# Four-layer multimodal transformer: expert attention, media cross attention, gated memory fusion

A Trainium2 kernel in raw Bass, and a series of changes to it. Each change is traced through the code, then its result is given.

The activations of 2048 tokens stay in SBUF as `x_t`, features on partitions, and each phase works on four groups of 512 tokens through `over_groups`, which runs group 0 and then a loop over the other three. A phase allocates its buffers on its own `ExitStack` and opens one `nc.Block()` with a program per engine: matmuls and transposes on the tensor engine, activations on the scalar engine, reductions and elementwise work on the vector engine, memsets and some elementwise work on gpsimd. Named semaphores, wrapped in `Signal`, order the engines; `upto(g, n)` is the count after `n` steps of group `g`. `x_done` marks the last update of a group of `x_t`, and `group_start` makes an engine that calls it wait for the preceding group's update. Media attention takes its heads in the order of `media_head`, and the rows of `o["wo"]` are packed in that order.

## The inputs

The reference program's inputs, by name, type and shape:

~~~text
x: float32 [16, 128, 256]
ctx_1024: float32 [16, 128, 128]
pos_1xS: int32 [1, 128]
mask_BxS_ik0: int32 [16, 128]
mask_BxS2_bk0: bool [16, 128]
L0_xattn_ln_in_w: float32 [256]
L0_xattn_ln_post_attn_w: float32 [256]
L0_xattn_ln_post_cross_w: float32 [256]
L0_xattn_v_qkv: float32 [256, 768]
L0_xattn_l_qkv: float32 [256, 768]
L0_xattn_v_dense: float32 [256, 256]
L0_xattn_l_dense: float32 [256, 256]
L0_xattn_cq_w: float32 [256, 128]
L0_xattn_ckv_w: float32 [128, 256]
L0_xattn_cdense_w: float32 [128, 256]
L0_xattn_v_gate: float32 [256, 688]
L0_xattn_v_up: float32 [256, 688]
L0_xattn_v_down: float32 [688, 256]
L0_xattn_l_gate: float32 [256, 688]
L0_xattn_l_up: float32 [256, 688]
L0_xattn_l_down: float32 [688, 256]
L1_xattn_ln_q_g: float32 [256]
L1_xattn_ln_q_b: float32 [256]
L1_xattn_Wq: float32 [256, 1024]
L1_xattn_Wkv: float32 [128, 2048]
L1_xattn_Wo: float32 [1024, 256]
L1_xattn_attn_gate: float32 [1]
L1_xattn_ln_ff_g: float32 [256]
L1_xattn_ln_ff_b: float32 [256]
L1_xattn_W1: float32 [256, 1024]
L1_xattn_W2: float32 [1024, 256]
L1_xattn_ff_gate: float32 [1]
L2_xattn_W_mem: float32 [256, 128]
L2_xattn_W_gate: float32 [256, 512]
L2_xattn_b_gate: float32 [256]
L2_xattn_norm_w: float32 [256]
L3_xattn_W_mem: float32 [256, 128]
L3_xattn_W_gate: float32 [256, 512]
L3_xattn_b_gate: float32 [256]
L3_xattn_norm_w: float32 [256]
~~~

## The kernel

This version passes the check below. Parts that the changes do not touch are left out, as marked.

~~~python
from contextlib import ExitStack
import numpy as np
import concourse.bass as bass
from concourse import mybir
P = 128
BATCHES, SEQ, DIM, CTX = 16, 128, 256, 128
TOKENS = BATCHES * SEQ
GROUP = 4
GROUPS = BATCHES // GROUP
GT = GROUP * SEQ
FC = DIM // P
HEADS = 16
QUAD = 4
QUADS = GROUP * HEADS // QUAD
HD0, HD0C, HD1 = 16, 8, 64
MLP0, MLP1 = 688, 1024
MT = MLP0 // P
MREST = MLP0 - MT * P
HTILES = 2 * MT + 1
REST_AT = 64
HALF = HD0 // 2
SLOTS = 6
SLOT_PARTS = ((0, 0), (0, 1), (0, 2), (1, 0), (1, 1), (2, 0))
ROPE_BASE = 10000.0
EPS_RMS, EPS_LN = 1e-6, 1e-5
MASKED = -3.38e38
F32, BF16, I32, U8 = mybir.dt.float32, mybir.dt.bfloat16, mybir.dt.int32, mybir.dt.uint8
ALU = mybir.AluOpType
ACT = mybir.ActivationFunctionType
AX_X = mybir.AxisListType.X
def media_head(q, i):
    return 2 * QUAD * (q // 2) + q % 2 + 2 * i
class Signal:
    def __init__(self, sem):
        self.sem, self.start, self.total, self.per_group = sem, 0, 0, 0
    def block(self, per_group, groups=GROUPS, amount=1):
        self.start += self.total
        self.per_group, self.amount = per_group * amount, amount
        self.total = self.per_group * groups
    def upto(self, g, n):
        return g * self.per_group + (self.start + n * self.amount)
def over_groups(eng, body):
    body(0, True)
    with eng.Fori(1, GROUPS) as g:
        body(g, False)
# ... lines 46 to 48 left out
def persistent(nc, ctx, a, out):
    count = [0]
    def sb(name, shape, dt=F32, on=ctx):
        count[0] += 1
        return on.enter_context(nc.sbuf_tensor(f"{name}_{count[0]}", shape, dt))
    def signal(name):
        return Signal(ctx.enter_context(nc.semaphore(name)))
# ... lines 56 to 70 left out
    pair = [ctx.enter_context(nc.psum_tensor(f"pair{i}", [P, 2, GT], F32)) for i in range(4)]
# ... lines 72 to 139 left out
    for w, some in zip(w_ready, loads):
        w.block(len(some), groups=1, amount=16)
    def load_weights(eng, n):
        for dst, src in loads[n]:
            eng.dma_start(dst, src).then_inc(w_ready[n].sem, 16)
    def weights_there(eng, n):
        eng.wait_ge(w_ready[n].sem, w_ready[n].total)
    def tok(view, g):
        return view[..., bass.ds(g * GT, GT)]
    with ExitStack() as own:
        tt = sb("tt", [P, TOKENS], I32, own)
        is_one = sb("is_one", [P, BATCHES, SEQ], F32, own)
        keys = sb("keys", [1, TOKENS // 4], I32, own)
        pos_i = sb("pos_i", [P, SEQ], I32, own)
        pos_f = sb("pos_f", [P, SEQ], F32, own)
        pos_neg = sb("pos_neg", [P, SEQ], F32, own)
        onehot = sb("onehot", [P, SEQ], F32, own)
        consts = sb("consts", [P, 2 * P + 1], F32, own)
        raw_gates = sb("raw_gates", [P, 2], F32, own)
        s["setup_d"].block(15, 1)
        s["setup_p"].block(4, 1)
        s["setup_a"].block(1, 1)
        s["loaded"].block(9, 1, 16)
        s["proj_ready"].block(1, 1)
        with nc.Block() as block:
            @block.sync
            def _(eng):
                for dst, src in ((x_t[:], a["x"]), (tt[:], a["tt"].partition_broadcast(P)),
                                 (consts[:], a["consts"]), (ident[:], a["ident"]),
                                 (pos_i[:], a["pos"].partition_broadcast(P)), (keys[:], a["keys"]),
                                 (scales[:], a["scales"]), (raw_gates[:], a["gates"].partition_broadcast(P)),
                                 (causal[:], a["causal"])):
                    eng.dma_start(dst, src).then_inc(s["loaded"].sem, 16)
                load_weights(eng, 0)
                load_weights(eng, 1)
            @block.gpsimd
            def _(eng):
                eng.memset(mean_w[:], 1.0 / DIM).then_inc(s["setup_p"].sem, 1)
                eng.memset(ones_row[:], 1.0).then_inc(s["setup_p"].sem, 1)
                eng.memset(eps_cols[:, 0:1], EPS_RMS).then_inc(s["setup_p"].sem, 1)
                eng.memset(eps_cols[:, 1:2], EPS_LN).then_inc(s["setup_p"].sem, 1)
            @block.scalar
            def _(eng):
                eng.wait_ge(s["loaded"].sem, s["loaded"].total)
                eng.activation(gates[:], raw_gates[:], ACT.Tanh).then_inc(s["setup_a"].sem, 1)
            @block.vector
            def _(eng):
                done = [0]
                def step(ins):
                    done[0] += 1
                    ins.then_inc(s["setup_d"].sem, 1)
                    eng.wait_ge(s["setup_d"].sem, done[0])
                eng.wait_ge(s["loaded"].sem, s["loaded"].total)
                step(eng.tensor_copy(pos_f[:], pos_i[:]))
                step(eng.tensor_scalar(pos_neg[:], pos_f[:], 0.0, float(SEQ), ALU.is_lt, ALU.mult))
                step(eng.tensor_tensor(pos_f[:], pos_f[:], pos_neg[:], ALU.add))
                step(eng.tensor_scalar(pos_f[:], pos_f[:], 0.0, float(SEQ - 1), ALU.max, ALU.min))
                step(eng.tensor_scalar(onehot[:], pos_f[:], consts[:, 2 * P:2 * P + 1], None, ALU.is_equal))
                step(eng.tensor_copy(ident_b[:], ident[:]))
                step(eng.tensor_scalar(is_one[:].rearrange("p b n -> p (b n)"), tt[:], 1.0, None, ALU.is_equal))
                vis = expert[:, 0, :].rearrange("p (b n) -> p b n", n=SEQ)
                step(eng.tensor_tensor(vis[:, :, 0:SEQ - 1], is_one[:, :, 0:SEQ - 1], is_one[:, :, 1:SEQ], ALU.mult))
                step(eng.memset(vis[:, :, SEQ - 1:SEQ], 0.0))
                step(eng.tensor_scalar(expert[:, 1, :], expert[:, 0, :], -1.0, 1.0, ALU.mult, ALU.add))
                step(eng.tensor_copy(rest_mask[0:REST_AT, :], expert[0:REST_AT, 0, :]))
                step(eng.tensor_copy(rest_mask[REST_AT:P, :], expert[REST_AT:P, 1, :]))
                step(eng.tensor_scalar(key_bias[:], keys[:].bitcast(U8), -1.0, -MASKED, ALU.add, ALU.mult))
                eng.wait_ge(s["proj_ready"].sem, s["proj_ready"].upto(0, 1))
                tables = bank[0][:, 0:2 * SEQ].rearrange("p (a n) -> p a n", a=2)
                step(eng.tensor_scalar(rope[:, 0], tables, HD0 ** -0.5, None, ALU.mult))
                step(eng.tensor_copy(rope[:, 1], tables))
            @block.tensor
            def _(eng):
                eng.wait_ge(s["setup_d"].sem, 5)
                eng.matmul(bank[0][:, 0:SEQ], consts[:, 0:P], onehot[:], start=True, stop=True)
                eng.matmul(bank[0][:, SEQ:2 * SEQ], consts[:, P:2 * P], onehot[:], start=True,
                           stop=True).then_inc(s["proj_ready"].sem, 1)
    class Norm:
        def __init__(self, own, scale, bias=None, src=None):
            self.scale, self.bias, self.src = scale, bias, src
            self.eps_col = eps_cols[:, 0:1] if bias is None else eps_cols[:, 1:2]
# ... lines 221 to 249 left out
        def vector(self, eng, g):
# ... lines 251 to 259 left out
            for c in range(FC):
                src = self.centred[:, c, :] if self.bias is not None else self.x(g)[:, c]
                eng.scalar_tensor_tensor(out=self.xn[:, c, :], in0=src, scalar=scales[:, self.scale, c:c + 1],
                                         in1=self.rstd[:], op0=ALU.mult, op1=ALU.mult).then_inc(s["xn_ready"].sem, 1)
            if self.bias is not None:
                for c in range(FC):
                    eng.wait_ge(s["xn_ready"].sem, s["xn_ready"].upto(g, c + 1))
                    eng.tensor_scalar(self.xn[:, c, :], self.xn[:, c, :], scales[:, self.bias, c:c + 1], None,
                                      ALU.add).then_inc(s["xn_ready"].sem, 1)
        def there(self, eng, g):
            eng.wait_ge(s["xn_ready"].sem, s["xn_ready"].upto(g, s["xn_ready"].per_group))
    def product(eng, to, factors):
        for n, (w, x) in enumerate(factors):
            mm = eng.matmul(to, w, x, start=n == 0, stop=n == len(factors) - 1)
        return mm
    class Attention:
        def __init__(self, own, hd, score, bias, value, turns, after, post, head=None):
            self.head = head or (lambda q, i: q * QUAD + i)
            self.hd, self.score, self.bias, self.value = hd, score, bias, value
# ... lines 279 to 292 left out
        def tensor(self, eng, g):
            def post(j):
                eng.wait_ge(s["norm_ready"].sem, s["norm_ready"].upto(g, self.after * (j + 1)))
                if j >= 2:
# ... lines 297 to 301 left out
            for n in range(self.steps()):
# ... lines 303 to 308 left out
                        w, x = self.score(b, self.head(q, h))
                        mm = eng.matmul(s_pair[:, n % 2, h * SEQ:(h + 1) * SEQ], w, x, start=self.bias is no_bias,
                                        stop=True, skip_group_check=True)
                    mm.then_inc(s["scores_ready"].sem, 1)
                if n >= 3 and n - 3 < QUADS:
                    m = n - 3
                    eng.wait_ge(s["pt_ready"].sem, s["pt_ready"].upto(g, m + 1))
                    if m >= 2:
                        eng.wait_ge(s["norm_ready"].sem, s["norm_ready"].upto(g, m - 1))
                    b, q = divmod(m, HEADS // QUAD)
                    for h in range(QUAD):
                        mm = eng.matmul(c_pair[:, m % 2, h * (self.hd + 1):(h + 1) * (self.hd + 1)],
                                        self.pt[:, m % 3, h, :], self.value(b, self.head(q, h)), start=True, stop=True,
                                        skip_group_check=True)
                    mm.then_inc(s["ctx_ready"].sem, 1)
                if 1 <= n <= QUADS:
                    m = n - 1
                    eng.wait_ge(s["p_ready"].sem, s["p_ready"].upto(g, m + 1))
                    if m >= 2:
                        eng.wait_ge(s["pt_ready"].sem, s["pt_ready"].upto(g, m - 1))
                    for h in range(QUAD):
                        mm = eng.transpose(t_pair[:, m % 2, h * SEQ:(h + 1) * SEQ], self.p[:, m % 2, h, :], ident[:])
                    mm.then_inc(s["turned_ready"].sem, 1)
                if n >= 4 and (n - 4) < QUADS and (n - 4 + 1) % self.after == 0:
                    post((n - 4) // self.after)
# ... lines 334 to 342 left out
        def vector(self, eng, g):
            for n in range(self.steps()):
                if n < QUADS:
# ... lines 346 to 348 left out
                    eng.tensor_reduce(self.nmax[:, n % 2, :], s_pair[:, n % 2, :].rearrange("p (h k) -> p h k", h=QUAD),
                                      AX_X, ALU.max, negate=True).then_inc(s["max_ready"].sem, 1)
                if n >= 3 and n - 3 < QUADS:
                    m = n - 3
# ... lines 353 to 361 left out
                    eng.tensor_tensor(
                        self.ctx[:, j % 2, part * self.width:(part + 1) * self.width].rearrange("p (h d) -> p h d", h=QUAD),
                        c[:, :, 0:self.hd], self.recip[:, m % 2, :].unsqueeze(2).to_broadcast([P, QUAD, self.hd]),
                        ALU.mult).then_inc(s["norm_ready"].sem, 1)
                if 1 <= n <= QUADS:
                    m = n - 1
# ... lines 368 to 381 left out
    class Split:
# ... lines 383 to 388 left out
        def scalar(self, eng, g):
            for i, src in enumerate(self.srcs):
                self.src_there(eng, g, i)
                eng.activation(self.parts[i][:, 0], src[:], ACT.Copy).then_inc(s["hi_ready"].sem, 1)
                eng.wait_ge(s["res_ready"].sem, s["res_ready"].upto(g, i + 1))
                eng.activation(self.parts[i][:, 1], self.res[:], ACT.Copy).then_inc(s["mid_ready"].sem, 1)
        def vector(self, eng, g, i):
            if i:
# ... lines 397 to 411 left out
    def residual(eng, g, banks, ready, n):
        eng.wait_ge(ready.sem, ready.upto(g, n))
        for m in range(FC):
            xs = x_t[:, m, bass.ds(g * GT, GT)]
            eng.tensor_tensor(xs, xs, banks[m], ALU.add).then_inc(s["x_done"].sem, 1)
    def group_start(eng, g, first):
        if not first:
            eng.wait_ge(s["x_done"].sem, s["x_done"].upto(g, 0))
    def self_attention():
        with ExitStack() as own:
# ... lines 422 to 436 left out
            s["setup_p"].block(1, 1)
            split.src_there = lambda eng, g, i: eng.wait_ge(s["rot_ready"].sem, s["rot_ready"].upto(g, 2 * i + 2))
            def causal_bias(eng, g, to, b):
                eng.matmul(to, ident_b[:], causal[:].unsqueeze(1).to_broadcast([P, QUAD, SEQ]), start=True, stop=False,
                           skip_group_check=True)
            def post(eng, g, j):
                src = g_pair[:, j % 2, 0:FC * P].rearrange("p (c n) -> p c n", c=FC)
                for e in range(2):
# ... lines 445 to 452 left out
                def _(eng):
                    def body(g, first):
                        for i, stack in enumerate((q_stack, k_stack)):
                            split.wait_parts(eng, g, i)
                            for half in range(2):
                                stack_rows(eng, stack, split.parts[i][:, :, half, :], i, half * SLOTS * HALF, HALF)
                    over_groups(eng, body)
                @block.gpsimd
                def _(eng):
                    eng.memset(val[:], 1.0).then_inc(s["setup_p"].sem, 1)
                    def body(g, first):
                        norm.there(eng, g)
                        group_start(eng, g, first)
                        mask = tok(expert[:, 1, :], g).unsqueeze(1).to_broadcast([P, FC, GT])
                        eng.tensor_tensor(xe[:, 1], norm.xn[:], mask, ALU.mult).then_inc(s["xl_ready"].sem, 1)
                    over_groups(eng, body)
                @block.scalar
                def _(eng):
                    eng.wait_ge(s["setup_p"].sem, s["setup_p"].upto(0, 1))
                    def body(g, first):
                        group_start(eng, g, first)
                        norm.scalar(eng, g)
                        split.scalar(eng, g)
                        for b in range(1, GROUP, 2):
                            eng.wait_ge(s["v_ready"].sem, s["v_ready"].upto(g, b + 1))
                            eng.activation(val[:, b, :, 0:HD0], bank[4 + b][:, 0:DIM].rearrange("p (h d) -> p h d", h=HEADS),
                                           ACT.Copy).then_inc(s["v_out_a"].sem, 1)
                        att.scalar(eng, g)
                    over_groups(eng, body)
# ... lines 482 to 542 left out
    def cross_attention():
        with ExitStack() as own:
# ... lines 545 to 564 left out
            with nc.Block() as block:
                @block.sync
                def _(eng):
                    load_weights(eng, 2)
                    def body(g, first):
                        group_start(eng, g, first)
                        eng.dma_start(context[:], tok(a["ctx"], g)).then_inc(s["ctx_loaded"].sem, 16)
                        split.wait_parts(eng, g, 0)
                        for i in range(2):
                            stack_rows(eng, stack[:, i], split.parts[0][:, :, i, :], i, 0, HD0C)
                    over_groups(eng, body)
                @block.gpsimd
                def _(eng):
                    eng.memset(val[:], 1.0).then_inc(s["setup_p"].sem, 1)
                @block.scalar
                def _(eng):
                    eng.wait_ge(s["setup_p"].sem, s["setup_p"].upto(0, 1))
                    def body(g, first):
                        group_start(eng, g, first)
                        norm.scalar(eng, g)
                        eng.wait_ge(s["proj_ready"].sem, s["proj_ready"].upto(g, 1))
                        eng.activation(qk[:, 0], bank[0], ACT.Copy, scale=HD0C ** -0.5).then_inc(s["rot_ready"].sem, 1)
                        eng.wait_ge(s["proj_ready"].sem, s["proj_ready"].upto(g, 2))
                        eng.activation(qk[:, 1], bank[1], ACT.Copy).then_inc(s["rot_ready"].sem, 1)
                        split.scalar(eng, g)
                        for b in range(1, GROUP, 2):
                            eng.wait_ge(s["v_ready"].sem, s["v_ready"].upto(g, b + 1))
                            eng.activation(val[:, b, :, 0:HD0C], bank[2 + b][:, 0:P].rearrange("p (h d) -> p h d", h=HEADS),
                                           ACT.Copy).then_inc(s["v_out_a"].sem, 1)
                        att.scalar(eng, g)
                    over_groups(eng, body)
                @block.vector
                def _(eng):
                    eng.wait_ge(s["setup_p"].sem, s["setup_p"].upto(0, 1))
                    def body(g, first):
                        group_start(eng, g, first)
                        norm.vector(eng, g)
                        for b in range(0, GROUP, 2):
                            eng.wait_ge(s["v_ready"].sem, s["v_ready"].upto(g, b + 1))
                            eng.tensor_copy(val[:, b, :, 0:HD0C], bank[2 + b][:, 0:P].rearrange("p (h d) -> p h d", h=HEADS))\
                               .then_inc(s["v_out_d"].sem, 1)
                        split.vector(eng, g, 0)
                        att.vector(eng, g)
                        residual(eng, g, (bank[0], bank[1]), s["out_ready"], 1)
                    over_groups(eng, body)
# ... lines 610 to 632 left out
    def expert_mlp():
        with ExitStack() as own:
# ... lines 635 to 641 left out
            with nc.Block() as block:
                @block.sync
                def _(eng):
                    load_weights(eng, 3)
                @block.gpsimd
                def _(eng):
                    def body(g, first):
                        norm.there(eng, g)
                        group_start(eng, g, first)
                        mask = tok(expert[:, 1, :], g).unsqueeze(1).to_broadcast([P, FC, GT])
                        eng.tensor_tensor(xe[:, 1], norm.xn[:], mask, ALU.mult).then_inc(s["xl_ready"].sem, 1)
                    over_groups(eng, body)
                @block.scalar
                def _(eng):
                    def body(g, first):
                        group_start(eng, g, first)
                        norm.scalar(eng, g)
                        for t in range(HTILES):
                            eng.wait_ge(s["proj_ready"].sem, s["proj_ready"].upto(g, t + 1))
                            if t >= 2:
                                eng.wait_ge(s["hid_ready"].sem, s["hid_ready"].upto(g, t - 1))
                            eng.activation(act[:, t % 2], pair[t % 2][:, 0, :], ACT.Silu).then_inc(s["act_ready"].sem, 1)
                    over_groups(eng, body)
                @block.vector
                def _(eng):
                    def body(g, first):
                        group_start(eng, g, first)
                        norm.vector(eng, g)
                        norm.there(eng, g)
                        mask = tok(expert[:, 0, :], g).unsqueeze(1).to_broadcast([P, FC, GT])
                        eng.tensor_tensor(xe[:, 0], norm.xn[:], mask, ALU.mult).then_inc(s["xv_ready"].sem, 1)
                        for t in range(HTILES):
                            eng.wait_ge(s["act_ready"].sem, s["act_ready"].upto(g, t + 1))
                            if t >= 3:
                                eng.wait_ge(s["hid_free"].sem, s["hid_free"].upto(g, t - 2))
                            eng.tensor_tensor(hid[:, t % 3], act[:, t % 2], pair[t % 2][:, 1, :], ALU.mult)\
                               .then_inc(s["hid_ready"].sem, 1)
                        last = hid[:, (HTILES - 1) % 3]
                        eng.wait_ge(s["hid_ready"].sem, s["hid_ready"].upto(g, HTILES))
                        eng.tensor_tensor(last, last, tok(rest_mask[:], g), ALU.mult).then_inc(s["hid_ready"].sem, 1)
                        residual(eng, g, (bank[4], bank[5]), s["hid_free"], HTILES)
                    over_groups(eng, body)
                @block.tensor
                def _(eng):
                    weights_there(eng, 2)
                    def body(g, first):
                        group_start(eng, g, first)
                        norm.tensor(eng, g)
                        eng.wait_ge(s["xv_ready"].sem, s["xv_ready"].upto(g, 1))
                        eng.wait_ge(s["xl_ready"].sem, s["xl_ready"].upto(g, 1))
                        for t in range(HTILES + 1):
                            if t < HTILES:
# ... lines 694 to 703 left out
                                eng.wait_ge(s["hid_ready"].sem, s["hid_ready"].upto(g, HTILES + 1 if t == HTILES else t))
                                for m in range(FC):
                                    mm = eng.matmul(bank[4 + m], w_down[:, k, m * P:(m + 1) * P], hid[:, k % 3],
                                                    start=k == 0, stop=k == HTILES - 1)
                                mm.then_inc(s["hid_free"].sem, 1)
                    over_groups(eng, body)
    def media_attention():
        TILES = HEADS * HD1 // P
        VHALF = HEADS // 2
        with ExitStack() as own:
            norm = Norm(own, LNQ_G, LNQ_B)
            context = sb("context_m", [P, GT], F32, own)
            bias_row = sb("bias_row", [1, GT], BF16, own)
            q = sb("q_m", [P, TILES, GT], F32, own)
            k = sb("k_m", [P, TILES, GT], F32, own)
            val = sb("val_m", [P, GROUP, HEADS, HD1 + 1], F32, own)
            jobs = [("q", t) for t in range(TILES)] + [("k", t) for t in range(TILES)] + \
                   [("v", n) for n in range(2 * GROUP)]
            for n, c in (("proj_ready", len(jobs)), ("proj_out_d", len(jobs) // 2), ("proj_out_a", len(jobs) // 2),
                         ("back_out", QUADS), ("out_ready", 1), ("x_done", FC)):
                s[n].block(c)
            s["ctx_loaded"].block(1, amount=16)
            s["setup_p"].block(1, 1)
            s["xl_ready"].block(1)
            def key_mask(eng, g, to, b):
                row = bias_row[0:1, b * SEQ:(b + 1) * SEQ].unsqueeze(1).to_broadcast([1, QUAD, SEQ])
                eng.matmul(to, ones_row[:], row, start=True, stop=False, skip_group_check=True)
            def score(b, h):
                rows = slice(HD1 * (h % 2), HD1 * (h % 2) + HD1)
                return q[rows, h // 2, b * SEQ:(b + 1) * SEQ], k[rows, h // 2, b * SEQ:(b + 1) * SEQ]
            def post(eng, g, j):
                b, part = divmod(j, HEADS // QUAD)
                eng.tensor_copy(q[:, 2 * part:2 * part + 2, b * SEQ:(b + 1) * SEQ],
                                g_pair[:, j % 2, 0:2 * P].rearrange("p (c n) -> p c n", c=2))\
                   .then_inc(s["back_out"].sem, 1)
            att = Attention(own, HD1, score, key_mask, lambda b, h: val[:, b, h, :], 2, 1, post,
                            head=media_head)
            def take(eng, g, n, scalar):
                kind, t = jobs[n]
                eng.wait_ge(s["proj_ready"].sem, s["proj_ready"].upto(g, n + 1))
                src = bank[n % 8]
                if kind == "v":
                    b, half = divmod(t, 2)
                    to = val[:, b, VHALF * half:VHALF * (half + 1), 0:HD1]
                    src = src.rearrange("p (h d) -> p h d", h=VHALF)
                else:
                    to = (q if kind == "q" else k)[:, t, :]
                scale = HD1 ** -0.5 if kind == "q" else 1.0
                if scalar:
                    eng.activation(to, src, ACT.Copy, scale=scale).then_inc(s["proj_out_a"].sem, 1)
                else:
                    eng.tensor_scalar(to, src, scale, None, ALU.mult).then_inc(s["proj_out_d"].sem, 1)
            with nc.Block() as block:
                @block.sync
                def _(eng):
                    load_weights(eng, 4)
                    def body(g, first):
                        group_start(eng, g, first)
                        eng.dma_start(context[:], tok(a["ctx"], g)).then_inc(s["ctx_loaded"].sem, 16)
                    over_groups(eng, body)
                @block.gpsimd
                def _(eng):
                    eng.memset(val[:], 1.0).then_inc(s["setup_p"].sem, 1)
                    def body(g, first):
                        group_start(eng, g, first)
                        eng.tensor_copy(bias_row[:], tok(key_bias[:], g)).then_inc(s["xl_ready"].sem, 1)
                    over_groups(eng, body)
                @block.scalar
                def _(eng):
                    eng.wait_ge(s["setup_p"].sem, s["setup_p"].upto(0, 1))
                    def body(g, first):
                        group_start(eng, g, first)
                        norm.scalar(eng, g)
                        for n in range(1, len(jobs), 2):
                            take(eng, g, n, True)
                        att.scalar(eng, g)
                    over_groups(eng, body)
                @block.vector
                def _(eng):
                    eng.wait_ge(s["setup_p"].sem, s["setup_p"].upto(0, 1))
                    def body(g, first):
                        group_start(eng, g, first)
                        norm.vector(eng, g)
                        for n in range(0, len(jobs), 2):
                            take(eng, g, n, False)
                        att.vector(eng, g)
                        eng.wait_ge(s["out_ready"].sem, s["out_ready"].upto(g, 1))
                        for m in range(FC):
                            xs = x_t[:, m, bass.ds(g * GT, GT)]
                            eng.scalar_tensor_tensor(out=xs, in0=bank[m], scalar=gates[:, 0:1], in1=xs, op0=ALU.mult,
                                                     op1=ALU.add).then_inc(s["x_done"].sem, 1)
                    over_groups(eng, body)
                @block.tensor
                def _(eng):
                    weights_there(eng, 3)
                    def body(g, first):
# ... lines 800 to 805 left out
                                out_of = s["proj_out_a"] if n % 2 else s["proj_out_d"]
                                eng.wait_ge(out_of.sem, out_of.upto(g, (n - 8) // 2 + 1))
                            if kind == "q":
                                f = [(w_q1[:, c, t * P:(t + 1) * P], norm.xn[:, c, :]) for c in range(FC)]
                            elif kind == "k":
                                f = [(w_k1[:, t * P:(t + 1) * P], context[:])]
                            else:
                                b, half = divmod(t, 2)
                                f = [(context[:, b * SEQ:(b + 1) * SEQ], w_v1[:, half * GT:(half + 1) * GT])]
                            product(eng, bank[n % 8], f).then_inc(s["proj_ready"].sem, 1)
                        for out_of in (s["proj_out_a"], s["proj_out_d"]):
                            eng.wait_ge(out_of.sem, out_of.upto(g, len(jobs) // 2))
                        eng.wait_ge(s["xl_ready"].sem, s["xl_ready"].upto(g, 1))
                        att.tensor(eng, g)
                        eng.wait_ge(s["back_out"].sem, s["back_out"].upto(g, QUADS))
                        for m in range(FC):
                            mm = product(eng, bank[m], [(w_o1[:, t, m * P:(m + 1) * P], q[:, t, :]) for t in range(TILES)])
                        mm.then_inc(s["out_ready"].sem, 1)
                    over_groups(eng, body)
    def feed_forward():
        TILES = MLP1 // P
        with ExitStack() as own:
            norm = Norm(own, LNF_G, LNF_B)
            hid = sb("hid_f", [P, 3, GT], F32, own)
            for n, k in (("proj_ready", TILES), ("hid_ready", TILES), ("hid_free", TILES), ("x_done", FC)):
                s[n].block(k)
            with nc.Block() as block:
                @block.sync
                def _(eng):
                    load_weights(eng, 5)
                @block.scalar
                def _(eng):
                    def body(g, first):
                        group_start(eng, g, first)
                        norm.scalar(eng, g)
                        for t in range(TILES):
                            eng.wait_ge(s["proj_ready"].sem, s["proj_ready"].upto(g, t + 1))
                            if t >= 3:
                                eng.wait_ge(s["hid_free"].sem, s["hid_free"].upto(g, t - 2))
                            eng.activation(hid[:, t % 3], bank[t % 4], ACT.Gelu).then_inc(s["hid_ready"].sem, 1)
                    over_groups(eng, body)
                @block.vector
                def _(eng):
                    def body(g, first):
                        group_start(eng, g, first)
                        norm.vector(eng, g)
                        eng.wait_ge(s["hid_free"].sem, s["hid_free"].upto(g, TILES))
                        for m in range(FC):
                            xs = x_t[:, m, bass.ds(g * GT, GT)]
                            eng.scalar_tensor_tensor(out=xs, in0=bank[4 + m], scalar=gates[:, 1:2], in1=xs, op0=ALU.mult,
                                                     op1=ALU.add).then_inc(s["x_done"].sem, 1)
                    over_groups(eng, body)
                @block.tensor
                def _(eng):
                    weights_there(eng, 4)
                    def body(g, first):
                        group_start(eng, g, first)
                        norm.tensor(eng, g)
                        norm.there(eng, g)
                        for t in range(TILES + 2):
                            if t < TILES:
                                if t >= 4:
                                    eng.wait_ge(s["hid_ready"].sem, s["hid_ready"].upto(g, t - 3))
                                product(eng, bank[t % 4], [(w_ff1[:, c, t * P:(t + 1) * P], norm.xn[:, c, :])
                                                           for c in range(FC)]).then_inc(s["proj_ready"].sem, 1)
                            if t >= 2:
                                k = t - 2
                                eng.wait_ge(s["hid_ready"].sem, s["hid_ready"].upto(g, k + 1))
                                for m in range(FC):
                                    mm = eng.matmul(bank[4 + m], w_ff2[:, k, m * P:(m + 1) * P], hid[:, k % 3],
                                                    start=k == 0, stop=k == TILES - 1)
                                mm.then_inc(s["hid_free"].sem, 1)
                    over_groups(eng, body)
    def memory_fusion(layer):
        w_mem, w_g, b_g = fuse_w[layer]
        last = layer == 1
        with ExitStack() as own:
# ... lines 883 to 903 left out
            s["bias_half"].block(1, 1)
            with nc.Block() as block:
                @block.sync
                def _(eng):
                    if not last:
                        load_weights(eng, 6)
                    def body(g, first):
                        group_start(eng, g, first)
                        eng.dma_start(context[:], tok(a["ctx"], g)).then_inc(s["ctx_loaded"].sem, 16)
                    over_groups(eng, body)
                @block.gpsimd
                def _(eng):
                    if last:
                        for g in range(GROUPS):
                            eng.wait_ge(s["x_done"].sem, s["x_done"].upto(g, FC))
                            eng.dma_start(out[:, :, g * GT:(g + 1) * GT], x_t[:, :, g * GT:(g + 1) * GT])\
                               .then_inc(s["stores"].sem, 16)
                        eng.wait_ge(s["stores"].sem, 16 * GROUPS)
                @block.scalar
                def _(eng):
                    weights_there(eng, 5 + layer)
                    eng.activation(half_b[:], b_g, ACT.Copy, scale=0.5).then_inc(s["bias_half"].sem, 1)
                    eng.wait_ge(s["bias_half"].sem, s["bias_half"].upto(0, 1))
                    def body(g, first):
                        group_start(eng, g, first)
                        eng.activation(xq[:], tok(x_t[:], g), ACT.Copy, scale=DIM ** -0.5)\
                           .then_inc(s["rot_ready"].sem, 1)
                        for c in range(FC):
                            eng.wait_ge(s["memt_ready"].sem, s["memt_ready"].upto(g, c + 1))
                            eng.activation(mem_t[:, c, :], bank[c], ACT.Copy).then_inc(s["mem_out"].sem, 1)
                        for b in range(GROUP):
                            eng.wait_ge(s["v_ready"].sem, s["v_ready"].upto(g, b + 1))
                            eng.activation(mem[:, b, :], bank[2 + b][:, 0:DIM], ACT.Copy).then_inc(s["mem_out"].sem, 1)
                        eng.wait_ge(s["max_ready"].sem, s["max_ready"].upto(g, 1))
                        for b in range(GROUP):
                            eng.activation(p[:, b, :], bank[6][:, b * SEQ:(b + 1) * SEQ], ACT.Exp, bias=nmax[:, b:b + 1],
                                           accum_out=sums[:, b:b + 1]).then_inc(s["p_ready"].sem, 1)
                        for m in range(FC):
                            eng.wait_ge(s["proj_ready"].sem, s["proj_ready"].upto(g, m + 1))
                            eng.activation(gate[:, m, :], bank[4 + m], ACT.Tanh, bias=half_b[:, m:m + 1], scale=0.5)\
                               .then_inc(s["act_ready"].sem, 1)
                        eng.wait_ge(s["res_ready"].sem, s["res_ready"].upto(g, 3 * FC))
                        norm.scalar(eng, g)
                    over_groups(eng, body)
                @block.vector
                def _(eng):
                    def body(g, first):
                        group_start(eng, g, first)
                        eng.wait_ge(s["scores_ready"].sem, s["scores_ready"].upto(g, 1))
                        eng.tensor_reduce(nmax[:], bank[6].rearrange("p (b k) -> p b k", b=GROUP), AX_X, ALU.max,
                                          negate=True).then_inc(s["max_ready"].sem, 1)
                        eng.wait_ge(s["p_ready"].sem, s["p_ready"].upto(g, GROUP))
                        eng.reciprocal(recip[:], sums[:]).then_inc(s["recip_ready"].sem, 1)
# ... lines 957 to 959 left out
                        eng.wait_ge(s["turned_ready"].sem, s["turned_ready"].upto(g, 1))
                        eng.tensor_copy(pt[:].rearrange("p b k -> p (b k)"), bank[7]).then_inc(s["pt_ready"].sem, 1)
                        for m in range(FC):
                            eng.wait_ge(s["ctx_ready"].sem, s["ctx_ready"].upto(g, m + 1))
                            eng.tensor_copy(mix[:, m, :], bank[m]).then_inc(s["mix_ready"].sem, 1)
                        r = s["res_ready"]
                        for m in range(FC):
                            eng.wait_ge(s["act_ready"].sem, s["act_ready"].upto(g, m + 1))
                            eng.tensor_scalar(gate[:, m, :], gate[:, m, :], 0.5, 0.5, ALU.mult, ALU.add).then_inc(r.sem, 1)
                            eng.wait_ge(r.sem, r.upto(g, 3 * m + 1))
                            eng.tensor_tensor(gate[:, m, :], gate[:, m, :], mix[:, m, :], ALU.mult).then_inc(r.sem, 1)
                            eng.wait_ge(r.sem, r.upto(g, 3 * m + 2))
                            eng.tensor_tensor(fused[:, m, :], gate[:, m, :], x_t[:, m, bass.ds(g * GT, GT)], ALU.add)\
# ... lines 973 to 976 left out
                        for m in range(FC):
                            eng.scalar_tensor_tensor(out=x_t[:, m, bass.ds(g * GT, GT)], in0=fused[:, m, :],
                                                     scalar=scales[:, norm.scale, m:m + 1], in1=norm.rstd[:], op0=ALU.mult,
                                                     op1=ALU.mult).then_inc(s["x_done"].sem, 1)
                    over_groups(eng, body)
                @block.tensor
                def _(eng):
                    weights_there(eng, 5 + layer)
                    def body(g, first):
# ... lines 986 to 993 left out
                        eng.wait_ge(s["mem_out"].sem, s["mem_out"].upto(g, FC))
                        eng.wait_ge(s["rot_ready"].sem, s["rot_ready"].upto(g, 1))
                        for b in range(GROUP):
                            cols = slice(b * SEQ, (b + 1) * SEQ)
# ... lines 998 to 1025 left out
def _laid_out(i):
# ... lines 1027 to 1030 left out
        return w.reshape(w.shape[0], HEADS, hd).transpose(0, 2, 1).reshape(w.shape[0], HEADS * hd)
    def by_feature(v):
        return v.reshape(FC, P).T
    def hidden_columns(v, l):
        rest = np.zeros((v.shape[0], P), v.dtype)
        rest[:, 0:MREST] = v[:, MT * P:]
        rest[:, REST_AT:REST_AT + MREST] = l[:, MT * P:]
        return np.concatenate([v[:, :MT * P], l[:, :MT * P], rest], axis=1)
    o = {}
    o["x"] = i["x"].reshape(TOKENS, FC, P).transpose(2, 1, 0)
    o["ctx"] = i["ctx_1024"].reshape(TOKENS, CTX).T
    o["tt"] = i["mask_BxS_ik0"].reshape(TOKENS)
    o["keys"] = i["mask_BxS2_bk0"].reshape(1, TOKENS).view(np.int32)
    o["pos"] = i["pos_1xS"].reshape(SEQ)
    for e in "vl":
        qkv = i[f"L0_xattn_{e}_qkv"]
        o[f"{e}_qk"] = np.concatenate([by_dim(qkv[:, :DIM], HD0), by_dim(qkv[:, DIM:2 * DIM], HD0)], axis=1)
        o[f"{e}_v"] = qkv[:, 2 * DIM:]
        o[f"{e}_dense"] = i[f"L0_xattn_{e}_dense"]
    o["cq"] = by_dim(i["L0_xattn_cq_w"], HD0C)
    o["ck"] = by_dim(i["L0_xattn_ckv_w"][:, :P], HD0C)
    o["cv"] = i["L0_xattn_ckv_w"][:, P:]
    o["cdense"] = i["L0_xattn_cdense_w"]
    o["gate0"] = hidden_columns(i["L0_xattn_v_gate"], i["L0_xattn_l_gate"])
    o["up0"] = hidden_columns(i["L0_xattn_v_up"], i["L0_xattn_l_up"])
    o["down0"] = hidden_columns(i["L0_xattn_v_down"].T, i["L0_xattn_l_down"].T).T
    order = [media_head(q, h) for q in range(HEADS // QUAD) for h in range(QUAD)]
    o["wq"] = i["L1_xattn_Wq"]
    o["wo"] = i["L1_xattn_Wo"].reshape(HEADS, HD1, DIM)[order].reshape(HEADS * HD1, DIM)
    o["wk"], o["wv"] = i["L1_xattn_Wkv"][:, :HEADS * HD1], i["L1_xattn_Wkv"][:, HEADS * HD1:]
    o["w1"], o["w2"] = i["L1_xattn_W1"], i["L1_xattn_W2"]
    for n in "23":
        o[f"mem{n}"] = i[f"L{n}_xattn_W_mem"].T
        o[f"g{n}"] = i[f"L{n}_xattn_W_gate"].T
        o[f"b{n}"] = by_feature(i[f"L{n}_xattn_b_gate"])
    o["scales"] = np.stack([by_feature(i[n]) for n in (
        "L0_xattn_ln_in_w", "L0_xattn_ln_post_cross_w", "L0_xattn_ln_post_attn_w", "L1_xattn_ln_q_g", "L1_xattn_ln_q_b",
        "L1_xattn_ln_ff_g", "L1_xattn_ln_ff_b", "L2_xattn_norm_w", "L3_xattn_norm_w")], axis=1)
    o["gates"] = np.concatenate([i["L1_xattn_attn_gate"], i["L1_xattn_ff_gate"]])
    inv = (1.0 / ROPE_BASE ** (np.arange(0, HD0, 2, dtype=f) / f(HD0))).astype(f)
    angle = np.outer(np.arange(SEQ, dtype=f), inv).astype(f)
# ... lines 1072 to 1077 left out
def kernel(**inputs):
# ... lines 1079 to 1082 left out
    aps = {n: nc.dram_tensor(f"in_{n}", v.shape, mybir.dt.from_np(v.dtype), kind="ExternalInput").ap()
           for n, v in arrays.items()}
    out = nc.dram_tensor("out_x", (P, FC, TOKENS), F32, kind="ExternalOutput").ap()
# ... lines 1086 to 1089 left out
~~~

## The check

Each version is built for the chip and then run in the instruction-level simulator with its race detector on. The run must end, and the outputs must be finite and agree with the reference within bounds. A version can fail by a data race (a PSUM bank conflict among them), a semaphore race, a deadlock, NaN or inf, wrong values, a read of memory that it has not written, or a refusal by the build. The simulator fills memory that was never written with NaN and refuses most reads of bytes that still belong to an earlier tile.

## Change 1, to the kernel above

This one passes the check and is taken as given; a later change starts from it.

~~~diff
--- before.py
+++ after.py
@@ -149,7 +149,7 @@
     with ExitStack() as own:
         tt = sb("tt", [P, TOKENS], I32, own)
         is_one = sb("is_one", [P, BATCHES, SEQ], F32, own)
-        keys = sb("keys", [1, TOKENS // 4], I32, own)
+        keys = sb("keys", [1, TOKENS], U8, own)
         pos_i = sb("pos_i", [P, SEQ], I32, own)
         pos_f = sb("pos_f", [P, SEQ], F32, own)
         pos_neg = sb("pos_neg", [P, SEQ], F32, own)
@@ -203,7 +203,7 @@
                 step(eng.tensor_scalar(expert[:, 1, :], expert[:, 0, :], -1.0, 1.0, ALU.mult, ALU.add))
                 step(eng.tensor_copy(rest_mask[0:REST_AT, :], expert[0:REST_AT, 0, :]))
                 step(eng.tensor_copy(rest_mask[REST_AT:P, :], expert[REST_AT:P, 1, :]))
-                step(eng.tensor_scalar(key_bias[:], keys[:].bitcast(U8), -1.0, -MASKED, ALU.add, ALU.mult))
+                step(eng.tensor_scalar(key_bias[:], keys[:], -1.0, -MASKED, ALU.add, ALU.mult))
                 eng.wait_ge(s["proj_ready"].sem, s["proj_ready"].upto(0, 1))
                 tables = bank[0][:, 0:2 * SEQ].rearrange("p (a n) -> p a n", a=2)
                 step(eng.tensor_scalar(rope[:, 0], tables, HD0 ** -0.5, None, ALU.mult))
@@ -724,9 +724,8 @@
                 s[n].block(c)
             s["ctx_loaded"].block(1, amount=16)
             s["setup_p"].block(1, 1)
-            s["xl_ready"].block(1)
             def key_mask(eng, g, to, b):
-                row = bias_row[0:1, b * SEQ:(b + 1) * SEQ].unsqueeze(1).to_broadcast([1, QUAD, SEQ])
+                row = key_bias[0:1, bass.ds(g * GT + b * SEQ, SEQ)].unsqueeze(1).to_broadcast([1, QUAD, SEQ])
                 eng.matmul(to, ones_row[:], row, start=True, stop=False, skip_group_check=True)
             def score(b, h):
                 rows = slice(HD1 * (h % 2), HD1 * (h % 2) + HD1)
@@ -764,10 +763,6 @@
                 @block.gpsimd
                 def _(eng):
                     eng.memset(val[:], 1.0).then_inc(s["setup_p"].sem, 1)
-                    def body(g, first):
-                        group_start(eng, g, first)
-                        eng.tensor_copy(bias_row[:], tok(key_bias[:], g)).then_inc(s["xl_ready"].sem, 1)
-                    over_groups(eng, body)
                 @block.scalar
                 def _(eng):
                     eng.wait_ge(s["setup_p"].sem, s["setup_p"].upto(0, 1))
@@ -815,7 +810,6 @@
                             product(eng, bank[n % 8], f).then_inc(s["proj_ready"].sem, 1)
                         for out_of in (s["proj_out_a"], s["proj_out_d"]):
                             eng.wait_ge(out_of.sem, out_of.upto(g, len(jobs) // 2))
-                        eng.wait_ge(s["xl_ready"].sem, s["xl_ready"].upto(g, 1))
                         att.tensor(eng, g)
                         eng.wait_ge(s["back_out"].sem, s["back_out"].upto(g, QUADS))
                         for m in range(FC):
@@ -913,6 +907,11 @@
                     over_groups(eng, body)
                 @block.gpsimd
                 def _(eng):
+                    def body(g, first):
+                        group_start(eng, g, first)
+                        eng.tensor_scalar(xq[:], tok(x_t[:], g), DIM ** -0.5, None, ALU.mult)\
+                           .then_inc(s["rot_ready"].sem, 1)
+                    over_groups(eng, body)
                     if last:
                         for g in range(GROUPS):
                             eng.wait_ge(s["x_done"].sem, s["x_done"].upto(g, FC))
@@ -926,8 +925,6 @@
                     eng.wait_ge(s["bias_half"].sem, s["bias_half"].upto(0, 1))
                     def body(g, first):
                         group_start(eng, g, first)
-                        eng.activation(xq[:], tok(x_t[:], g), ACT.Copy, scale=DIM ** -0.5)\
-                           .then_inc(s["rot_ready"].sem, 1)
                         for c in range(FC):
                             eng.wait_ge(s["memt_ready"].sem, s["memt_ready"].upto(g, c + 1))
                             eng.activation(mem_t[:, c, :], bank[c], ACT.Copy).then_inc(s["mem_out"].sem, 1)
@@ -1040,7 +1037,7 @@
     o["x"] = i["x"].reshape(TOKENS, FC, P).transpose(2, 1, 0)
     o["ctx"] = i["ctx_1024"].reshape(TOKENS, CTX).T
     o["tt"] = i["mask_BxS_ik0"].reshape(TOKENS)
-    o["keys"] = i["mask_BxS2_bk0"].reshape(1, TOKENS).view(np.int32)
+    o["keys"] = i["mask_BxS2_bk0"].reshape(1, TOKENS).view(np.uint8)
     o["pos"] = i["pos_1xS"].reshape(SEQ)
     for e in "vl":
         qkv = i[f"L0_xattn_{e}_qkv"]
~~~

## Change 2, on top of change 1

This one passes the check and is taken as given; a later change starts from it.

~~~diff
--- before.py
+++ after.py
@@ -713,7 +713,6 @@
         with ExitStack() as own:
             norm = Norm(own, LNQ_G, LNQ_B)
             context = sb("context_m", [P, GT], F32, own)
-            bias_row = sb("bias_row", [1, GT], BF16, own)
             q = sb("q_m", [P, TILES, GT], F32, own)
             k = sb("k_m", [P, TILES, GT], F32, own)
             val = sb("val_m", [P, GROUP, HEADS, HD1 + 1], F32, own)
~~~

## Change 3, to the kernel above

~~~diff
--- before.py
+++ after.py
@@ -913,6 +913,11 @@
                     over_groups(eng, body)
                 @block.gpsimd
                 def _(eng):
+                    def body(g, first):
+                        group_start(eng, g, first)
+                        eng.tensor_scalar(xq[:], tok(x_t[:], g), DIM ** -0.5, None, ALU.mult)\
+                           .then_inc(s["rot_ready"].sem, 1)
+                    over_groups(eng, body)
                     if last:
                         for g in range(GROUPS):
                             eng.wait_ge(s["x_done"].sem, s["x_done"].upto(g, FC))
@@ -926,8 +931,6 @@
                     eng.wait_ge(s["bias_half"].sem, s["bias_half"].upto(0, 1))
                     def body(g, first):
                         group_start(eng, g, first)
-                        eng.activation(xq[:], tok(x_t[:], g), ACT.Copy, scale=DIM ** -0.5)\
-                           .then_inc(s["rot_ready"].sem, 1)
                         for c in range(FC):
                             eng.wait_ge(s["memt_ready"].sem, s["memt_ready"].upto(g, c + 1))
                             eng.activation(mem_t[:, c, :], bank[c], ACT.Copy).then_inc(s["mem_out"].sem, 1)
~~~

The change moves the scaling of `x_t` into `xq` in `memory_fusion` from the scalar engine to a per-group loop on gpsimd, placed ahead of the output stores. Two things are to be checked: whether `x_done` and `rot_ready` order each gpsimd write of `xq` against the tensor engine's reads, and whether the `x_done` waits of the store loop still guard each group of `x_t` when it runs after that loop.

Gpsimd writes `xq` once per trip with one `rot_ready` increment, and the scalar engine's increment is gone, so the tensor engine's `upto(g, 1)` still counts one per group. By the Trainium skill's page on the GPSIMD engine, an instruction completes only when all eight cores have finished, so the increment covers the whole tile. The tensor engine reads after it; the vector engine waits for `scores_ready` and only afterwards updates that group of `x_t`, with two `x_done` increments. `group_start` makes the next trip wait for both. Each write of `xq` thus follows the previous write and its readers. Trip 0 has no `x_done` wait, and the scalar engine's had none: the end of the preceding block orders it.

Relative to the phase's start, the store loop waits for `x_done` at 2, 4, 6 and 8. The scaling loop needs at most 6, and nothing it waits for depends on a store, so both loops finish. The vector engine writes a group's `x_t` columns for the last time before that group's count, so each store reads final data.

Verdict: it passes the check.

Result: the version passed the check.

## Change 4, on top of change 2

~~~diff
--- before.py
+++ after.py
@@ -1050,9 +1050,7 @@
     o["gate0"] = hidden_columns(i["L0_xattn_v_gate"], i["L0_xattn_l_gate"])
     o["up0"] = hidden_columns(i["L0_xattn_v_up"], i["L0_xattn_l_up"])
     o["down0"] = hidden_columns(i["L0_xattn_v_down"].T, i["L0_xattn_l_down"].T).T
-    order = [media_head(q, h) for q in range(HEADS // QUAD) for h in range(QUAD)]
-    o["wq"] = i["L1_xattn_Wq"]
-    o["wo"] = i["L1_xattn_Wo"].reshape(HEADS, HD1, DIM)[order].reshape(HEADS * HD1, DIM)
+    o["wq"], o["wo"] = i["L1_xattn_Wq"], i["L1_xattn_Wo"]
     o["wk"], o["wv"] = i["L1_xattn_Wkv"][:, :HEADS * HD1], i["L1_xattn_Wkv"][:, HEADS * HD1:]
     o["w1"], o["w2"] = i["L1_xattn_W1"], i["L1_xattn_W2"]
     for n in "23":
~~~

The change packs `o["wo"]` from `L1_xattn_Wo` in its original row order, dropping the reordering of heads by `media_head`. Two things are to be checked: whether the rows of `w_o1` follow the head order in which `post` leaves the context in `q`, and whether the heads that `score` reads from `q` and `k` match the column order of `o["wq"]` and `o["wk"]`.

`Attention` is built with `head=media_head`, so the value results of quad `part` are heads `media_head(part, 0)` to `media_head(part, 3)`. `post` copies the four heads of 64 rows into tiles `2 * part` and `2 * part + 1` of `q`. The 16 row blocks therefore hold heads 0, 2, 4, 6, 1, 3, 5, 7, 8, 10, 12, 14, 9, 11, 13, 15. The final product pairs `w_o1[:, t, m * P:(m + 1) * P]` with `q[:, t, :]`, row by row. With `L1_xattn_Wo` unpermuted, row block s of the weights belongs to head s. Block 1 multiplies the context of head 2 by the weights of head 1, and only blocks 0, 7, 8 and 15 agree.

The columns of `o["wq"]` and `o["wk"]` are still in the original order. Tile t of `q` and of `k` is columns 128t onward, and `score` reads head h at tile `h // 2`, rows from `HD1 * (h % 2)`, so scores and contexts are right. The damage is confined to the output projection, where 12 of 16 heads meet foreign weights; shapes and waits match, so wrong numbers enter `x_t`.

Verdict: it gives wrong values.

Result: the version gave wrong values.

~~~text
output 0 (16, 128, 256): relative error 2.115e-01 (under 2e-2 is asked for); farthest at (1, 75, 218): 0.008588265627622604 for 2.591573715209961
~~~

## Change 5, to the kernel above

~~~diff
--- before.py
+++ after.py
@@ -736,8 +736,7 @@
                 eng.tensor_copy(q[:, 2 * part:2 * part + 2, b * SEQ:(b + 1) * SEQ],
                                 g_pair[:, j % 2, 0:2 * P].rearrange("p (c n) -> p c n", c=2))\
                    .then_inc(s["back_out"].sem, 1)
-            att = Attention(own, HD1, score, key_mask, lambda b, h: val[:, b, h, :], 2, 1, post,
-                            head=media_head)
+            att = Attention(own, HD1, score, key_mask, lambda b, h: val[:, b, h, :], 2, 1, post)
             def take(eng, g, n, scalar):
                 kind, t = jobs[n]
                 eng.wait_ge(s["proj_ready"].sem, s["proj_ready"].upto(g, n + 1))
@@ -764,10 +763,6 @@
                 @block.gpsimd
                 def _(eng):
                     eng.memset(val[:], 1.0).then_inc(s["setup_p"].sem, 1)
-                    def body(g, first):
-                        group_start(eng, g, first)
-                        eng.tensor_copy(bias_row[:], tok(key_bias[:], g)).then_inc(s["xl_ready"].sem, 1)
-                    over_groups(eng, body)
                 @block.scalar
                 def _(eng):
                     eng.wait_ge(s["setup_p"].sem, s["setup_p"].upto(0, 1))
@@ -815,7 +810,6 @@
                             product(eng, bank[n % 8], f).then_inc(s["proj_ready"].sem, 1)
                         for out_of in (s["proj_out_a"], s["proj_out_d"]):
                             eng.wait_ge(out_of.sem, out_of.upto(g, len(jobs) // 2))
-                        eng.wait_ge(s["xl_ready"].sem, s["xl_ready"].upto(g, 1))
                         att.tensor(eng, g)
                         eng.wait_ge(s["back_out"].sem, s["back_out"].upto(g, QUADS))
                         for m in range(FC):
@@ -913,6 +907,11 @@
                     over_groups(eng, body)
                 @block.gpsimd
                 def _(eng):
+                    def body(g, first):
+                        group_start(eng, g, first)
+                        eng.tensor_scalar(xq[:], tok(x_t[:], g), DIM ** -0.5, None, ALU.mult)\
+                           .then_inc(s["rot_ready"].sem, 1)
+                    over_groups(eng, body)
                     if last:
                         for g in range(GROUPS):
                             eng.wait_ge(s["x_done"].sem, s["x_done"].upto(g, FC))
@@ -926,8 +925,6 @@
                     eng.wait_ge(s["bias_half"].sem, s["bias_half"].upto(0, 1))
                     def body(g, first):
                         group_start(eng, g, first)
-                        eng.activation(xq[:], tok(x_t[:], g), ACT.Copy, scale=DIM ** -0.5)\
-                           .then_inc(s["rot_ready"].sem, 1)
                         for c in range(FC):
                             eng.wait_ge(s["memt_ready"].sem, s["memt_ready"].upto(g, c + 1))
                             eng.activation(mem_t[:, c, :], bank[c], ACT.Copy).then_inc(s["mem_out"].sem, 1)
~~~

The change drops `head=media_head` from the media `Attention`, removes the gpsimd copy into `bias_row` with its `xl_ready` wait, and moves the `xq` scaling in `memory_fusion` to gpsimd. Two things are to be checked: whether the head order in `q` after `post` matches the rows of `o["wo"]`, and whether `bias_row` holds the current group's key mask when `key_mask` reads it.

Without `head`, slot h of quad `q` is head `q * QUAD + h`, so `post` leaves heads 0 to 15 in plain order. `o["wo"]` is still packed by `media_head`, as 0, 2, 4, 6, 1, 3, 5, 7 and so on, and 12 of 16 row blocks belong to another head. That mismatch of rows is a fault, and it acts in the product with `w_o1`, after the wait for `back_out` of all quads.

`key_mask` in this version still takes its row from `bias_row[0:1, b * SEQ:(b + 1) * SEQ]`. The only printed writer was gpsimd's `tensor_copy` from `key_bias`, which is deleted along with the `xl_ready` wait. The `sb` call only reserves the bytes, in space that earlier phases have used. In trip 0 the tensor engine passes the `proj_out_a` and `proj_out_d` waits, enters `att.tensor`, and its first mask matmul reads `bias_row` before any write. This precedes the first `post`, so it is met before the head fault. The simulator refuses such a read; a chip would add leftover bytes to the scores as a mask.

Verdict: it reads memory that it has not written, or goes out of bounds.

Result: the version read memory that it had not written, or went out of bounds.

~~~text
RuntimeError: Attempt to read data for sbuf tensor bias_row_75 (id: 80) accessed memory that's potentially conflicting with
  - xe_m_66 (line 53, 
~~~
